# A change to a kernel

A Trainium2 kernel in Tile. Each change is traced through the code before it is run; then its result is given, and at the end why.

## The inputs

From the reference program:

~~~python
kernel_name = 'mk_gnn_resnorm_d1_gnn_r8_62d724'
~~~

The reference program's inputs, by name, type and shape:

~~~text
x: float32 [8192, 256]
src: int32 [131072]
dst: int32 [131072]
edge_attr_64: float32 [131072, 64]
L0_gnn_w_e: float32 [64, 256]
L0_gnn_b_e: float32 [256]
L0_gnn_w1: float32 [256, 256]
L0_gnn_b1: float32 [256]
L0_gnn_w2: float32 [256, 256]
L0_gnn_b2: float32 [256]
L0_gnn_bn1_g: float32 [256]
L0_gnn_bn1_b: float32 [256]
L0_gnn_in_w: float32 [768, 256]
L0_gnn_in_b: float32 [768]
L0_gnn_out_w: float32 [256, 256]
L0_gnn_out_b: float32 [256]
L0_gnn_bn2_g: float32 [256]
L0_gnn_bn2_b: float32 [256]
L0_gnn_m_w1: float32 [256, 512]
L0_gnn_m_b1: float32 [512]
L0_gnn_m_w2: float32 [512, 256]
L0_gnn_m_b2: float32 [256]
L0_gnn_bn3_g: float32 [256]
L0_gnn_bn3_b: float32 [256]
~~~

## The kernel

This version passes the check below.

~~~python
from contextlib import ExitStack
import concourse.bass as bass
import concourse.tile as tile
from concourse import mybir
from concourse.bass import ds
from concourse.masks import make_identity
from concourse._compat import with_exitstack
FP = mybir.dt.float32
I32 = mybir.dt.int32
AF = mybir.ActivationFunctionType
ALU = mybir.AluOpType
AX = mybir.AxisListType
PSUM = bass.MemoryType.PSUM
DRAM = bass.MemoryType.DRAM
PE = mybir.EngineType.PE
P = 128
N, C, E, ED, H, NPG = 8192, 256, 131072, 64, 4, 32
DH = C // H
KC = C // P
BE = 1024
NB = E // BE
NH = 4
WN = P // NH
TJ = BE // NH // P
TB = NH * TJ
QR = 32
EQ = P // QR
NPB = N // NB
WB = 160
WL = 48
CH = 512
NCH = N // CH
BPC = NB // NCH
TN = CH // P
GT = P // NPG
NX = 20
ND = 2
NV = 26
TAIL = 104
SHARE = 0.42
AGG_ROWS = N + 2 * P
TE = 8
RS = 1.0 / (1.0 + 1e-5) ** 0.5
LN_EPS = 1e-5
REST = -1.0
PAUSE = -2.0
def slack(b):
    p = min(max(0.5, b / NB), (b + 1) / NB) if b < NB // 2 else max(min(0.5, (b + 1) / NB), b / NB)
    return min(WL, -8 * (-(2 + 2 * WL * (p * (1 - p)) ** 0.5) // 8))
SLACK = [int(slack(b)) for b in range(NB)]
def first_node(b):
    return b * NPB - SLACK[b]
def window(b):
    return NPB + 2 * SLACK[b]
VECS = ["b1", "b2", "bn1_g", "bn1_b", "in_b", "out_b", "bn2_g", "bn2_b", "m_b1", "m_b2", "bn3_g", "bn3_b"]
@with_exitstack
def gnn_kernel(ctx: ExitStack, tc: tile.TileContext, x, src, dst, edge_attr, w, out):
    nc = tc.nc
    const = ctx.enter_context(tc.tile_pool(name="const", bufs=1))
    dram = ctx.enter_context(tc.tile_pool(name="dram", bufs=1, space=DRAM))
    srcd = const.tile([P, ND * NH, TJ], I32, name="srcd")
    for b in range(ND):
        for m in range(EQ):
            (nc.sync, nc.scalar)[m % 2].dma_start(
                srcd[m * QR : (m + 1) * QR, b * NH : (b + 1) * NH, :],
                src[b * BE : (b + 1) * BE].rearrange("(g j r m) -> m r g j", j=TJ, r=QR, m=EQ)[m],
            )
    ident = const.tile([P, P], FP, name="ident")
    make_identity(nc, ident)
    iota_n = const.tile([P, WB], FP, name="iota_n")
    nc.gpsimd.iota(iota_n, pattern=[[1, WB]], base=0, channel_multiplier=0, allow_small_or_imprecise_dtypes=True)
    iota_p = const.tile([P, 1], FP, name="iota_p")
    nc.gpsimd.iota(iota_p, pattern=[[0, 1]], base=0, channel_multiplier=1, allow_small_or_imprecise_dtypes=True)
    eps_t = const.tile([P, 1], FP, name="eps_t")
    nc.vector.memset(eps_t, LN_EPS)
    sel = const.tile([P, P], FP, name="sel")
    nc.vector.memset(sel, 0.0)
    for h in range(2):
        nc.vector.memset(sel[h * ED : h * ED + 1, :], 1.0)
    xb = dram.tile([N, C], FP, name="xb")
    agg = dram.tile([AGG_ROWS, C], FP, name="agg")
    srci = const.tile([P, NB, TB], I32, name="srci")
    rel = const.tile([P, NB, TB], FP, name="rel")
    wrow = const.tile([P, NB], FP, name="wrow")
    width = const.tile([1, 1], I32, name="width")
    we = const.tile([P, C], FP, name="we")
    be = const.tile([P, C], FP, name="be")
    w1 = const.tile([P, KC, C], FP, name="w1")
    w2 = const.tile([P, KC, C], FP, name="w2")
    mw1 = const.tile([P, KC, 2 * C], FP, name="mw1")
    mw2 = const.tile([P, 2 * KC, C], FP, name="mw2")
    inT = const.tile([P, KC, 3 * C], FP, name="inT")
    outT = const.tile([P, KC, C], FP, name="outT")
    nrows = sum(w[v].shape[0] // P for v in VECS)
    vec = const.tile([P, nrows], FP, name="vec")
    col = {}
    r = 0
    for v in VECS:
        n = w[v].shape[0] // P
        col[v] = (r, n)
        r += n
    def v_(name, i=0, n=1):
        return vec[:, col[name][0] + i : col[name][0] + i + n]
    bd = const.tile([P, TN, H, GT, NPG], FP, name="bd")
    s1 = const.tile([P, KC], FP, name="s1")
    s2 = const.tile([P, KC], FP, name="s2")
    s3 = const.tile([P, KC], FP, name="s3")
    s12 = const.tile([P, KC], FP, name="s12")
    cA = const.tile([P, KC], FP, name="cA")
    c3 = const.tile([P, KC], FP, name="c3")
    fast = ExitStack()
    epool = fast.enter_context(tc.tile_pool(name="edge", bufs=1))
    npool = fast.enter_context(tc.tile_pool(name="node", bufs=1))
    pps = fast.enter_context(tc.tile_pool(name="fast_ps", bufs=1, space=PSUM))
    def bank():
        return pps.tile([P, CH], FP, name="at", tag="at", bufs=3)
    def bank2():
        return pps.tile([P, 2, CH], FP, name="pe", tag="pe", bufs=2)
    xs_of = {}
    def gather(b):
        xs = epool.tile([P, NH, TJ, C], FP, name="xs", tag="xs", bufs=4)
        for h in range(NH):
            for j in range(TJ):
                idx = srcd[:, b * NH + h, j : j + 1] if b < ND else srci[:, b, h * TJ + j : h * TJ + j + 1]
                nc.gpsimd.indirect_dma_start(
                    out=xs[:, h, j, :],
                    out_offset=None,
                    in_=x if b < NX else xb[:, :],
                    in_offset=bass.IndirectOffsetOnAxis(ap=idx, axis=0),
                )
        xs_of[b] = xs
    ea_of = {}
    def load_edges(b):
        ea = ea_of[b] = epool.tile([P, QR + NH * EQ * ED], FP, name="ea", tag="ea", bufs=2)
        for j in range(TJ):
            for i in range(ED // QR):
                p0, c0 = j * ED + i * QR, (1 - i) * QR
                nc.sync.dma_start(
                    ea[p0 : p0 + QR, c0 : c0 + NH * EQ * ED].rearrange("r (g d) -> r g d", g=NH),
                    edge_attr[b * BE : (b + 1) * BE, :].rearrange("(g j r m) d -> j r g (m d)", j=TJ, r=QR, m=EQ)[j],
                )
    gather(0)
    gather(1)
    eaT_of, spots = {}, []
    def between():
        for do in spots:
            do()
    def edge_transpose(b):
        ea = ea_of.pop(b)
        eaT = eaT_of[b] = epool.tile([P, NH * EQ, QR], FP, name="eaT", tag="eaT", bufs=2)
        nc.vector.transpose(eaT, ea[:, QR:].rearrange("p (g d) -> p g d", d=ED)[:, :, :QR])
    pe_of, msg_of, oh_of, pw_of, newest = {}, {}, {}, {}, {}
    def edge_products(b, pairs=range(0, NH, 2)):
        eaT = eaT_of[b].rearrange("p (h m) r -> p h (m r)", h=NH)
        for h in pairs:
            pe = bank2().rearrange("p i (u c) -> p i u c", u=2)
            half = [slice(i * ED, (i + 1) * ED) for i in range(2)]
            if b < NX:
                for i, rows in enumerate(half):
                    nc.tensor.matmul(
                        pe[:, i], sel[rows, :], be[rows, None, :].to_broadcast([ED, 2, C]), start=True, stop=False, skip_group_check=True
                    )
            for u in range(2):
                for i, rows in enumerate(half):
                    nc.tensor.matmul(
                        pe[:, i, u, :], eaT[rows, h + u], we[rows, :], start=(b >= NX), stop=True, skip_group_check=True
                    )
            pe_of[b, h] = pe
    def next_edges(b):
        if b < NB:
            edge_transpose(b)
        if b + 2 < NB:
            load_edges(b + 2)
    def edge_messages(b, pairs=range(0, NH, 2)):
        xs = xs_of[b]
        if b not in msg_of:
            msg_of[b] = epool.tile([P, NH, TJ, C], FP, name="msg", tag="msg", bufs=3)
        msg = msg_of[b]
        n = 2 if b < NB - 1 else 1
        for h in pairs:
            pe = pe_of.pop((b, h))
            for u in range(0, 2, n):
                hs = slice(h + u, h + u + n)
                for js in [slice(0, TJ)] if n == 2 or h + u < NH - 1 else [slice(j, j + 1) for j in range(TJ)]:
                    nc.vector.tensor_add(
                        msg[:, hs, js].rearrange("p u i c -> p i u c"), pe[:, js, u : u + n, :],
                        xs[:, hs, js].rearrange("p u i c -> p i u c"),
                    )
                    nc.scalar.activation(msg[:, hs, js], msg[:, hs, js], AF.Relu)
        between()
    def edge_hot(b):
        oh = oh_of[b] = epool.tile([P, TB, WN], FP, name="oh", tag="oh", bufs=2)
        for t0 in range(0, TB, TB // 2):
            ts = slice(t0, t0 + TB // 2)
            nc.vector.tensor_tensor(
                oh[:, ts],
                iota_n[:, None, :WN].to_broadcast([P, TB // 2, WN]),
                rel[:, b, ts, None].to_broadcast([P, TB // 2, WN]),
                ALU.is_equal,
            )
    def group_sums(pw, i, b, turns):
        for h, j in turns:
            nc.tensor.matmul(
                pw[h * WN : (h + 1) * WN, i, :], oh_of[b][:, h * TJ + j, :], msg_of[b][:, h, j, :],
                start=(j == 0), stop=(j == TJ - 1), skip_group_check=True,
            )
    def some_sums(b, groups):
        if b not in pw_of:
            pw_of[b] = pps.tile([P, 2, C], FP, name="pw", tag="pw", bufs=1)
        group_sums(pw_of[b], 0, b, [(h, j) for h in groups for j in range(TJ)])
    def edge_sums(blocks):
        n = len(blocks)
        pw = pw_of.pop(blocks[0], None)
        if pw is None:
            pw = pps.tile([P, 2, C], FP, name="pw", tag="pw", bufs=1)
            for i, b in enumerate(blocks):
                group_sums(pw, i, b, [(h, j) for j in range(TJ) for h in range(NH)])
        ws = epool.tile([P, 2, C], FP, name="ws", tag="ws", bufs=2)
        newest["ws"] = nc.scalar.copy(ws[:, :n], pw[:, :n]).ins
        oh2 = epool.tile([P, 2, WB], FP, name="oh2", tag="oh2")
        for i, b in enumerate(blocks):
            wn = window(b)
            nc.vector.tensor_scalar(oh2[:, i, :wn], iota_n[:, :wn], wrow[:, b : b + 1], None, ALU.is_equal)
        return blocks, ws, oh2
    def edge_place(blocks, ws, oh2):
        l2 = pps.tile([P, KC, C], FP, name="l2", tag="pw", bufs=1)
        last = len(blocks) - 1
        n = first_node(blocks[0])
        for i, b in enumerate(blocks):
            at, wn = first_node(b) - n, window(b)
            for k in range(KC):
                nc.tensor.matmul(
                    l2[:, k, at : at + wn], ws[:, i, k * P : (k + 1) * P], oh2[:, i, :wn],
                    start=(i == 0 and k == 0), stop=(i == last), skip_group_check=True,
                )
        end = max(first_node(b) + window(b) for b in blocks)
        for c in range(max(n, 0) // CH, (min(end, N) - 1) // CH + 1):
            assert chunk[c]["v"]
            a, z = max(n, c * CH), min(end, (c + 1) * CH)
            xT = chunk[c]["xT"][:, :, a - c * CH : z - c * CH]
            newest["xT"] = nc.vector.tensor_add(xT, l2[:, :, a - n : z - n], xT).ins
    chunk = [{} for _ in range(NCH)]
    stated = [True]
    def load_nodes(n0, st, pool):
        xn = st["xn"] = pool.tile([P, TN, C], FP, name="xn", tag="xn", bufs=4)
        nc.sync.dma_start(xn, x[ds(n0, CH), :].rearrange("(t p) c -> p t c", p=P))
    with tc.tile_pool(name="setup", bufs=1) as sp:
        srci_r = npool.tile([P, BE], I32, name="srci_r", tag="y")
        nc.sync.dma_start(srci_r, src.rearrange("(s e) -> s e", s=NB))
        load_edges(0)
        dsti_r = npool.tile([P, BE], I32, name="dsti_r", tag="h1")
        for h in range(2):
            nc.sync.dma_start(we[h * ED : (h + 1) * ED, :], w["w_e"])
        load_edges(1)
        nc.sync.dma_start(be, w["b_e"][None, :].to_broadcast([P, C]))
        nc.sync.dma_start(dsti_r, dst.rearrange("(s e) -> s e", s=NB))
        in_r = npool.tile([P, 3 * KC, C], FP, name="in_r", tag="m1")
        out_r = npool.tile([P, KC, C], FP, name="out_r", tag="vn")
        vec_r = npool.tile([nrows, P], FP, name="vec_r", tag="pr")
        for v in VECS:
            r, n = col[v]
            nc.sync.dma_start(vec_r[r : r + n, :], w[v].rearrange("(r p) -> r p", p=P))
        nc.sync.dma_start(in_r, w["in_w"].rearrange("(o p) c -> p o c", p=P))
        load_nodes(0, chunk[0], npool)
        nc.sync.dma_start(out_r, w["out_w"].rearrange("(o p) c -> p o c", p=P))
        load_nodes(CH, chunk[1], npool)
        srcf = npool.tile([P, NH * TJ, EQ, QR], FP, name="srcf", tag="zT")
        nc.vector.tensor_copy(srcf, srci_r.rearrange("s (t r m) -> s t m r", r=QR, m=EQ))
        for h in range(NH):
            ps = bank()[:, : TJ * NB].rearrange("p (j s) -> p j s", j=TJ)
            for j in range(TJ):
                nc.tensor.transpose(ps[:, j, :], srcf[:, h * TJ + j].rearrange("s m r -> s (m r)"), ident)
            nc.vector.tensor_copy(srci[:, :, h * TJ : (h + 1) * TJ].rearrange("p s j -> p j s"), ps)
        for b in range(2):
            edge_transpose(b)
            load_edges(b + 2)
        edge_products(0)
        next_edges(2)
        edge_messages(0)
        nc.vector.memset(bd, 0.0)
        def turned(rows, cols, no):
            for o in range(no):
                ps = bank()[:, : KC * P].rearrange("p (k n) -> p k n", k=KC)
                for k in range(KC):
                    nc.tensor.transpose(ps[:, k, :], rows[:, o, k * P : (k + 1) * P], ident)
                nc.scalar.copy(cols[:, :, o * P : (o + 1) * P], ps)
        turned(in_r, inT, 3 * KC)
        ps = bank()[:, :nrows]
        nc.tensor.transpose(ps, vec_r, ident[:nrows, :nrows])
        nc.vector.tensor_copy(vec, ps)
        for s, g in ((s1, "bn1_g"), (s2, "bn2_g"), (s3, "bn3_g")):
            nc.vector.tensor_scalar(s, v_(g, 0, KC), RS, None, ALU.mult)
        nc.vector.tensor_add(s12, s1, s2)
        t1 = sp.tile([P, KC], FP, name="t1")
        t2 = sp.tile([P, KC], FP, name="t2")
        nc.vector.tensor_mul(t1, s1, v_("b2", 0, KC))
        nc.vector.tensor_mul(t2, s2, v_("out_b", 0, KC))
        nc.vector.tensor_add(t1, t1, v_("bn1_b", 0, KC))
        nc.vector.tensor_add(t2, t2, v_("bn2_b", 0, KC))
        nc.vector.tensor_add(cA, t1, t2)
        t3 = sp.tile([P, KC], FP, name="t3")
        nc.vector.tensor_mul(t3, s3, v_("m_b2", 0, KC))
        nc.vector.tensor_add(c3, t3, v_("bn3_b", 0, KC))
        turned(out_r, outT, KC)
        dstf = npool.tile([P, NH * TJ, EQ, QR], FP, name="dstf", tag="oT")
        nc.vector.tensor_copy(dstf, dsti_r.rearrange("s (t r m) -> s t m r", r=QR, m=EQ))
        dst3 = dstf.rearrange("s (h j) m r -> s h (j m r)", j=TJ)
        lo = sp.tile([P, NH], FP, name="lo")
        hi = sp.tile([P, NH], FP, name="hi")
        nc.vector.tensor_reduce(lo, dst3, AX.X, ALU.min)
        nc.vector.tensor_reduce(hi, dst3, AX.X, ALU.max)
        for h in range(NH):
            nc.vector.tensor_scalar(dst3[:, h], dst3[:, h], lo[:, h : h + 1], None, ALU.subtract)
        for h in range(NH):
            ps = bank()[:, : TJ * NB].rearrange("p (j s) -> p j s", j=TJ)
            for j in range(TJ):
                nc.tensor.transpose(ps[:, j, :], dstf[:, h * TJ + j].rearrange("s m r -> s (m r)"), ident)
            nc.vector.tensor_copy(rel[:, :, h * TJ : (h + 1) * TJ].rearrange("p s j -> p j s"), ps)
        base = sp.tile([P, 1], FP, name="base")
        top = sp.tile([P, 1], FP, name="top")
        wide_by = sp.tile([P, 1], FP, name="wide_by")
        ups = [b for b in range(1, NB) if SLACK[b] != SLACK[b - 1]]
        assert all(abs(SLACK[b] - SLACK[b - 1]) == 8 for b in ups)
        fell = [b for b in ups if SLACK[b] < SLACK[b - 1]]
        nc.vector.tensor_scalar(wide_by, iota_p, float(ups[0]), None, ALU.is_ge)
        for b in ups[1:]:
            nc.vector.scalar_tensor_tensor(
                wide_by, iota_p, float(b), wide_by, op0=ALU.is_lt if b in fell else ALU.is_ge, op1=ALU.add
            )
        nc.vector.tensor_scalar(wide_by, wide_by, 8.0, float(SLACK[0] - 8 * len(fell)), ALU.mult, ALU.add)
        nc.vector.tensor_scalar(base, iota_p, float(NPB), wide_by, ALU.mult, ALU.subtract)
        nc.vector.tensor_scalar(top, iota_p, float(NPB), wide_by, ALU.mult, ALU.add)
        over = sp.tile([P, 3, NH], FP, name="over")
        nc.vector.tensor_sub(over[:, 0, :], hi, lo)
        nc.vector.tensor_scalar(over[:, 0, :], over[:, 0, :], float(WN - 1), None, ALU.subtract)
        nc.vector.tensor_scalar(lo, lo, base, None, ALU.subtract)
        nc.vector.tensor_scalar(over[:, 1, :], lo, -1.0, None, ALU.mult)
        nc.vector.tensor_scalar(over[:, 2, :], hi, top, float(NPB - 1), ALU.subtract, ALU.subtract)
        worst = sp.tile([P, 1], FP, name="worst")
        nc.vector.tensor_reduce(worst, over.rearrange("p a h -> p (a h)"), AX.X, ALU.max)
        lo2 = npool.tile([P, NH, WN], FP, name="lo2", tag="qk")
        nc.vector.tensor_copy(lo2, lo[:, :, None].to_broadcast([P, NH, WN]))
        iota_w = sp.tile([P, 1], FP, name="iota_w")
        nc.vector.tensor_copy(iota_w, iota_p)
        for h in range(1, NH):
            step = sp.tile([P, 1], FP, name="step", tag="step", bufs=2)
            nc.vector.tensor_scalar(step, iota_p, float(h * WN), float(-WN), ALU.is_ge, ALU.mult)
            nc.vector.tensor_add(iota_w, iota_w, step)
        ps = bank()[:, : 2 * NB].rearrange("p (i s) -> p i s", i=2)
        nc.tensor.transpose(ps[:, 0, :], lo2.rearrange("p h n -> p (h n)"), ident)
        nc.tensor.transpose(ps[:, 1, :], worst.to_broadcast([P, P]), ident)
        nc.vector.tensor_scalar(wrow, ps[:, 0, :], iota_w, None, ALU.add)
        widthf = sp.tile([1, 1], FP, name="widthf")
        nc.vector.tensor_reduce(widthf, ps[0:1, 1, :], AX.X, ALU.max)
        nc.vector.tensor_scalar(widthf, widthf, 0.0, None, ALU.max)
        nc.vector.tensor_copy(width, widthf)
    def attention_front(n0, st, pool, bank):
        if "xn" not in st:
            load_nodes(n0, st, pool)
            yield REST
        xn = st["xn"]
        xT = st["xT"] = pool.tile([P, KC, CH], FP, name="xT", tag="xT", bufs=4)
        hA = st["hA"] = pool.tile([P, KC, CH], FP, name="hA", tag="hA", bufs=4)
        for k in range(KC):
            ps = bank()
            for t in range(TN):
                nc.tensor.transpose(ps[:, t * P : (t + 1) * P], xn[:, t, k * P : (k + 1) * P], ident)
            nc.scalar.copy(xT[:, k, :], ps)
            nc.scalar.activation(
                hA[:, k, :], xT[:, k, :], AF.Identity, scale=s12[:, k : k + 1], bias=cA[:, k : k + 1]
            )
        yield 0.9
        qk = st["qk"] = pool.tile([P, 2 * KC, CH], FP, name="qk", tag="qk")
        for o in range(2 * KC):
            ps = bank()
            for k in range(KC):
                nc.tensor.matmul(
                    ps, inT[:, k, o * P : (o + 1) * P], xT[:, k, :], start=(k == 0), stop=(k == KC - 1)
                )
            nc.scalar.activation(qk[:, o, :], ps, AF.Identity, bias=v_("in_b", o))
            st["front"] = o == 2 * KC - 1
            yield 1.7
    def attention_back(st, pool, bank, bank2):
        xT, hA, qk = st["xT"], st["hA"], st["qk"]
        vn = pool.tile([P, TN, C], FP, name="vn", tag="vn")
        for t0 in range(0, TN, 2):
            ps = bank()
            for t in range(t0, t0 + 2):
                for k in range(KC):
                    nc.tensor.matmul(
                        ps[:, (t - t0) * C : (t - t0 + 1) * C],
                        xT[:, k, t * P : (t + 1) * P],
                        inT[:, k, 2 * C :],
                        start=(k == 0),
                        stop=(k == KC - 1),
                    )
            nc.vector.tensor_copy(vn[:, t0 : t0 + 2, :].rearrange("p t c -> p (t c)"), ps)
            st["v"] = t0 + 2 == TN
            yield 1.7
        pr = pool.tile([P, TN, H, NPG], FP, name="pr", tag="pr")
        for hh in range(H // 2):
            two = bank2()
            for t in range(TN):
                for s in range(2):
                    a = t * P
                    nc.tensor.matmul(
                        two[:, s, a : a + P],
                        qk[s * DH : (s + 1) * DH, hh, a : a + P],
                        qk[s * DH : (s + 1) * DH, KC + hh, a : a + P],
                        start=True,
                        stop=True,
                    )
            two4 = two.rearrange("p s (t k) -> p s t k", t=TN)
            for g in range(GT):
                q = slice(g * NPG, (g + 1) * NPG)
                nc.scalar.copy(pr[q, :, 2 * hh : 2 * hh + 2, :].rearrange("p t s k -> p s t k"), two4[q, :, :, q])
        st["scores"] = True
        yield 1.8
        prf = pr.rearrange("p t h k -> p (t h k)")
        pr3 = pr.rearrange("p t h k -> p (t h) k")
        mx = pool.tile([P, TN * H], FP, name="mx", tag="mx")
        nc.vector.tensor_reduce(mx, pr3, AX.X, ALU.max)
        parts = [slice(a, a + H) for a in range(0, TN * H, H)]
        for q in parts:
            nc.vector.tensor_sub(pr3[:, q], pr3[:, q], mx[:, q, None].to_broadcast([P, H, NPG]))
        nc.scalar.activation(prf, prf, AF.Exp, scale=1.0 / DH**0.5)
        yield PAUSE if stated[0] else 0.0
        sm = pool.tile([P, TN * H], FP, name="sm", tag="sm")
        nc.vector.tensor_reduce(sm, pr3, AX.X, ALU.add)
        nc.vector.reciprocal(sm, sm)
        for q in parts:
            nc.vector.tensor_mul(pr3[:, q], pr3[:, q], sm[:, q, None].to_broadcast([P, H, NPG]))
        for g in range(GT):
            q = slice(g * NPG, (g + 1) * NPG)
            nc.vector.transpose(bd[q, :, :, g, :].rearrange("p t h q -> p (t h) q"), pr3[q])
        yield REST
        oT = pool.tile([P, KC, CH], FP, name="oT", tag="oT")
        for k in range(KC):
            ps = bank()
            for t in range(TN):
                for s in range(2):
                    h = 2 * k + s
                    nc.tensor.matmul(
                        ps[s * DH : (s + 1) * DH, t * P : (t + 1) * P],
                        vn[:, t, h * DH : (h + 1) * DH],
                        bd[:, t, h].rearrange("p g q -> p (g q)"),
                        start=True,
                        stop=True,
                    )
            nc.scalar.activation(oT[:, k, :], ps, AF.Identity, bias=v_("in_b", 2 * KC + k))
        yield 1.8
        for o in range(KC):
            ps = bank()
            for k in range(KC):
                nc.tensor.matmul(
                    ps, outT[:, k, o * P : (o + 1) * P], oT[:, k, :], start=(k == 0), stop=(k == KC - 1)
                )
            nc.vector.scalar_tensor_tensor(
                hA[:, o, :], ps, s2[:, o : o + 1], hA[:, o, :], op0=ALU.mult, op1=ALU.add
            )
            st["done"] = o == KC - 1
            yield 1.7
    def dense(n0, st, pool, bank, a=0, z=CH, own=("h1", "m1", "zT", "y", "")):
        assert st["done"]
        w, cs = z - a, slice(a, z)
        tiles = [(t // P, min(P, w - t)) for t in range(0, w, P)]
        whole, nt, part = w // P, len(tiles), w / CH
        groups = ([(P, slice(0, whole))] if whole else []) + ([(w % P, slice(whole, nt))] if w % P else [])
        xr = st["xn"][:, a // P : a // P + nt, :]
        tT, hA = st["xT"][:, :, cs], st["hA"][:, :, cs]
        def layer(wt, nk, o, act):
            ps = bank()[:, :w]
            for k in range(nk):
                nc.tensor.matmul(
                    ps, wt[:, k, o * P : (o + 1) * P], act[:, k, :], start=(k == 0), stop=(k == nk - 1)
                )
            return ps
        h1 = pool.tile([P, KC, w], FP, name="h1", tag=own[0])
        for o in range(KC):
            newest["relu"] = nc.scalar.activation(h1[:, o, :], layer(w1, KC, o, tT), AF.Relu, bias=v_("b1", o)).ins
            yield 1.7 * part
        for o in range(KC):
            newest["dense"] = nc.vector.scalar_tensor_tensor(
                hA[:, o, :], layer(w2, KC, o, h1), s1[:, o : o + 1], hA[:, o, :], op0=ALU.mult, op1=ALU.add
            ).ins
            yield 1.7 * part
        m1 = pool.tile([P, 2 * KC, w], FP, name="m1", tag=own[1])
        for o in range(2 * KC):
            newest["relu"] = nc.scalar.activation(m1[:, o, :], layer(mw1, KC, o, hA), AF.Relu, bias=v_("m_b1", o)).ins
            yield 1.7 * part
        zT = pool.tile([P, KC, w], FP, name="zT", tag=own[2])
        for o in range(KC):
            nc.scalar.activation(
                zT[:, o, :], hA[:, o, :], AF.Identity, scale=s3[:, o : o + 1], bias=c3[:, o : o + 1]
            )
        y = pool.tile([P, nt, C], FP, name="y", tag=own[3])
        st6 = pool.tile([P, TN, 6], FP, name="st", tag="st" + own[4])
        mv = pool.tile([P, TN, 2], FP, name="mv", tag="mv" + own[4])
        for o in range(KC):
            newest["dense"] = nc.vector.scalar_tensor_tensor(
                zT[:, o, :], layer(mw2, 2 * KC, o, m1), s3[:, o : o + 1], zT[:, o, :], op0=ALU.mult, op1=ALU.add
            ).ins
            yield 3.4 * part
        for t2 in range(0, nt, 2):
            n2 = min(2, nt - t2)
            ps = bank()[:, : n2 * C].rearrange("p (t c) -> p t c", t=n2)
            for t, wt in tiles[t2 : t2 + n2]:
                for k in range(KC):
                    nc.tensor.transpose(
                        ps[:wt, t - t2, k * P : (k + 1) * P], zT[:, k, t * P : t * P + wt], ident
                    )
            for wt, ts in groups:
                lo, hi = max(ts.start, t2), min(ts.stop, t2 + n2)
                if lo < hi:
                    nc.vector.tensor_add(y[:wt, lo:hi, :], ps[:wt, lo - t2 : hi - t2, :], xr[:wt, lo:hi, :])
        for t, wt in tiles:
            nc.vector.bn_stats(st6[:wt, t, :], y[:wt, t, :])
            nc.vector.bn_aggr(mv[:wt, t, :], st6[:wt, t, :])
        rstd = pool.tile([P, TN], FP, name="rstd", tag="rstd" + own[4])
        for wt, ts in groups:
            nc.scalar.activation(rstd[:wt, ts], mv[:wt, ts, 1], AF.Sqrt, bias=eps_t[:wt])
        st["dense"] = z == CH
        yield 0.9 * part
        for wt, ts in groups:
            nc.vector.reciprocal(rstd[:wt, ts], rstd[:wt, ts])
        for t, wt in tiles:
            nc.vector.tensor_scalar(
                y[:wt, t, :], y[:wt, t, :], mv[:wt, t, 0:1], rstd[:wt, t : t + 1], ALU.subtract, ALU.mult
            )
        for wt, ts in groups:
            n = wt * (ts.stop - ts.start)
            nc.sync.dma_start(
                out[ds(n0 + a + ts.start * P, n), :].rearrange("(t p) c -> p t c", p=wt), y[:wt, ts, :]
            )
        yield 0.0
    xp_of = {}
    steps = [[("m1", 0, 2), ("y", 2, 1)], [("h1", 3, 1), ("zT", 4, 1)], [("m1", 5, 2), ("y", 7, 1)],
             [("h1", 8, 1), ("zT", 9, 1)], [("m1", 10, 2), ("y", 12, 1)], [("h1", 13, 1), ("zT", 14, 1)],
             [("y", 15, 1)]]
    def rows(ap, c, n):
        return ap[c * CH : (c + n) * CH, :].rearrange("(p t) c -> p t c", p=P)
    def copy_load(i):
        for tag, c, n in steps[i] if i < len(steps) else []:
            xp = xp_of[c] = npool.tile([P, n * TN, C], FP, name="xp", tag=tag)
            nc.sync.dma_start(xp, rows(x, c, n))
    def copy_stream(i):
        for _, c, n in steps[i] if 0 <= i < len(steps) else []:
            xp = xp_of[c]
            for r in range(n * TN):
                nc.vector.tensor_add(xp[:, r, :], xp[:, r, :], be)
                if r == n * TN - 1:
                    nc.sync.dma_start(rows(xb, c, n), xp)
                    xp_of.pop(c)
                yield
    copying = [iter(())]
    def copy_some(n=1):
        for _ in range(n):
            next(copying[0], None)
    class Work:
        def __init__(self, n):
            self.streams = [[] for _ in range(n)]
            self.rest, self.turn, self.owed = [0] * n, 0, 0.0
            self.at, self.placed_at = [0.0] * n, 0.0
            self.paced_from, self.paced_to, self.seen, self.credit = 1e9, 0.0, 0.0, 0.0
        def add(self, stream, ready, gen):
            self.streams[stream].append((ready, gen))
        def may(self, i):
            s = self.streams[i]
            return s and not self.rest[i] and s[0][0]()
        def run(self, us):
            self.owed += us
            n = len(self.streams)
            self.rest = [max(r - 1, 0) for r in self.rest]
            while self.owed > 0:
                turns = [i % n for i in range(self.turn, self.turn + n)]
                i = next((i for i in turns if self.may(i)), None)
                if i is None:
                    break
                t = next(self.streams[i][0][1], None)
                if t is None:
                    self.streams[i].pop(0)
                elif t in (REST, PAUSE):
                    self.rest[i] = 2 if t == REST else 1
                else:
                    self.owed -= t
                    self.turn = (i + 1) % n
                    if t > 0:
                        between()
            self.owed = min(self.owed, 2.0)
        def step(self, t, until):
            if self.paced_from <= t < self.paced_to:
                self.credit += SHARE * (t - max(self.seen, self.paced_from))
                self.seen = t
                if self.credit < -0.02:
                    return min(until, t - self.credit / SHARE)
            n = len(self.streams)
            for i in [k % n for k in range(self.turn, self.turn + n)]:
                while self.streams[i] and self.streams[i][0][0]() and t >= self.at[i]:
                    d = next(self.streams[i][0][1], None)
                    if d is None:
                        self.streams[i].pop(0)
                        self.at[i] = max(self.at[i], self.placed_at)
                    elif d == REST:
                        self.at[i] = t + 6.0
                    elif d > 0:
                        t += d
                        if self.paced_from <= t:
                            self.credit -= d
                        self.at[i], self.turn = t + 0.5, (i + 1) % n
                        return t
            later = [a for a, q in zip(self.at, self.streams) if q and q[0][0]() and a > t]
            return min([until, *later])
        def finish(self):
            while any(self.streams):
                self.run(1e9)
    BACK, FRONT, DENSE, DENSE2 = range(4)
    work = Work(4)
    PER = 5.1
    PER_X = 4.2
    OTHER = ("vn", "qk", "oT", "pr", "o")
    placed = -1
    with tc.manual_schedule(engines={PE}):
        def last_of(c, z=CH):
            return max(b for b in range(NB) if first_node(b) < c * CH + z)
        def summed(c, z=CH):
            last = last_of(c, z)
            return lambda: placed >= last and chunk[c].get("done") and not xp_of and b > 2
        for c in range(NCH):
            st, before, same = chunk[c], chunk[c - 1], chunk[c - 4]
            front = attention_front(c * CH, st, npool, bank)
            if c < 2:
                next(front)
            work.add(
                FRONT,
                lambda c=c, b=before, s=same: (c < 1 or b.get("scores"))
                and (c < 4 or s.get("dense")),
                front,
            )
            work.add(BACK, lambda s=st: s.get("front"), attention_back(st, npool, bank, bank2))
            if c < NCH - 2:
                work.add(DENSE, summed(c), dense(c * CH, st, npool, bank))
        for i, c, a, z in (
            (DENSE2, NCH - 2, 0, CH // 2), (DENSE, NCH - 2, CH // 2, 3 * P), (DENSE, NCH - 2, 3 * P, CH),
            (DENSE2, NCH - 1, 0, P),
            (DENSE, NCH - 1, P, 2 * P), (DENSE2, NCH - 1, 2 * P, 3 * P), (DENSE, NCH - 1, 3 * P, CH),
        ):
            d = dense(c * CH, chunk[c], npool, bank, a, z, *([OTHER] if i == DENSE2 else []))
            ready = summed(c, z)
            if i == DENSE2:
                ready = lambda r=ready: r() and chunk[NCH - 1].get("done")
            work.add(i, ready, d)
        spots.append(copy_some)
        early = ExitStack()
        early.enter_context(tc.manual_schedule(engines={mybir.EngineType.DVE, mybir.EngineType.Activation}))
        sums, waiting = None, []
        b = 0
        while b < TAIL:
            if b == NV:
                early.close()
                stated[0] = False
            blocks, per = range(b, b + 2), 2 * (PER_X if b < NX else PER)
            copying[0] = copy_stream(b // 2 - 1)
            for i in blocks:
                if i + 2 < NB:
                    gather(i + 2)
                if 4 <= i < 8:
                    wt, name = ((w1, "w1"), (w2, "w2"), (mw1, "m_w1"), (mw2, "m_w2"))[i - 4]
                    nc.sync.dma_start(wt, w[name].rearrange("(k p) m -> p k m", p=P))
            if b:
                edge_products(b)
                edge_messages(b)
                next_edges(b + 2)
            if waiting:
                sums = edge_sums(waiting)
            waiting = list(blocks)
            if not stated[0]:
                work.run(0.2 * per)
            edge_products(b + 1)
            edge_messages(b + 1)
            next_edges(b + 3)
            if stated[0]:
                for i in blocks:
                    edge_hot(i)
                    copy_some(2)
            work.run((0.3 if stated[0] else 0.1) * per)
            copy_load(b // 2)
            if sums:
                edge_place(*sums)
                placed, sums = sums[0][-1], None
            work.run(0.2 * per)
            if not stated[0]:
                for i in blocks:
                    edge_hot(i)
            work.run(0.5 * per)
            copy_some(4 * TN)
            b += 2
        came = [7.9 + 10.035 * (i + 1) for i in range(NB)]
        t, l = came[b - 2] + 20, b - 2
        p, m, s = [b, 0], [b, 0], [b - 2, 0]
        added = dict(((i, k), came[i] - 1.2 + 2.5 * k) for i in range(b) for k in range(2))
        summed_at, bank_free = {}, t
        work.at = [t] * len(work.streams)
        work.paced_from, work.paced_to = came[115], came[124]
        def onward(at):
            at[:] = [at[0] + at[1], 1 - at[1]]
        while l < NB:
            times = [1e9] * 4
            if l < s[0]:
                times[0] = summed_at[l] + 0.7
            elif tuple(s) < tuple(m):
                i, k = s
                times[1] = max(added[i, k] + 1.2, bank_free)
                if i == NB - 1:
                    times[1] = max(came[i] + (0.2, 1.0)[k], bank_free)
            if p[0] < NB and (p[0] - 1, p[1]) < tuple(m):
                times[2] = added[p[0] - 1, p[1]]
            if tuple(m) < tuple(p):
                times[3] = came[m[0]] - 2.5 * (1 - m[1])
            if t >= times[0]:
                edge_place(*sums)
                placed = l
                t += 0.6
                bank_free = work.placed_at = t + 0.7
                l += 1
            elif t >= times[1]:
                i, k = s
                last = range(NH - 1, NH) if i == NB - 1 else range(NH // 2, NH)
                some_sums(i, last if k else range(last.start))
                t += 0.14 * TJ * (len(last) if k else last.start)
                if k:
                    sums = edge_sums([i])
                    summed_at[i] = t
                onward(s)
            elif t >= times[3]:
                with ExitStack() as behind:
                    for i in newest.values():
                        behind.enter_context(tc.issue_after(i))
                    edge_messages(m[0], (2 * m[1],))
                added[tuple(m)] = max(t, came[m[0]] - 2.5 * (1 - m[1])) + 1.3
                onward(m)
            elif t >= times[2]:
                i, k = p
                if not k and i + 2 < NB:
                    gather(i + 2)
                edge_products(i, (2 * k,))
                if k:
                    next_edges(i + 2)
                else:
                    edge_hot(i)
                t += 1.0
                onward(p)
            elif l == s[0] - 1 == NB - 1:
                t = times[0]
            else:
                t = work.step(t, min(times))
        work.finish()
    fast.close()
    wide = nc.values_load(width[0:1, 0:1])
    with tc.If(wide > 0):
        with tc.tile_pool(name="gen", bufs=1) as pool, tc.tile_pool(name="gen_ps", bufs=1, space=PSUM) as ps_pool:
            iota_g = pool.tile([P, P], FP, name="iota_g")
            nc.vector.tensor_copy(iota_g, iota_n[:, :P])
            before = pool.tile([P, P], FP, name="before")
            nc.vector.tensor_scalar(before, iota_g, iota_p, None, ALU.is_lt)
            spare = pool.tile([P, 1], FP, name="spare")
            nc.vector.tensor_scalar(spare, iota_p, float(AGG_ROWS - P), None, ALU.add)
            zeros = pool.tile([P, C], FP, name="zeros")
            nc.vector.memset(zeros, 0.0)
            nc.sync.dma_start(
                agg.rearrange("(p r) c -> p r c", p=P), zeros[:, None, :].to_broadcast([P, AGG_ROWS // P, C])
            )
            with tc.For_i(0, E, P * TE) as e0:
                ea = pool.tile([P, TE, ED], FP, name="gea")
                nc.sync.dma_start(ea, edge_attr[ds(e0, P * TE), :].rearrange("(p j) d -> p j d", j=TE))
                si = pool.tile([P, TE], I32, name="gsi")
                nc.sync.dma_start(si, src[ds(e0, P * TE)].rearrange("(p j) -> p j", j=TE))
                di = pool.tile([P, TE], I32, name="gdi")
                nc.sync.dma_start(di, dst[ds(e0, P * TE)].rearrange("(p j) -> p j", j=TE))
                df = pool.tile([P, TE], FP, name="gdf")
                nc.vector.tensor_copy(df, di)
                xs = pool.tile([P, TE, C], FP, name="gxs")
                for j in range(TE):
                    nc.gpsimd.indirect_dma_start(
                        out=xs[:, j, :],
                        out_offset=None,
                        in_=xb[:, :],
                        in_offset=bass.IndirectOffsetOnAxis(ap=si[:, j : j + 1], axis=0),
                    )
                for j in range(TE):
                    tp = ps_pool.tile([ED, P], FP, name="gtp", bufs=1)
                    nc.tensor.transpose(tp, ea[:, j, :], ident)
                    et = pool.tile([ED, P], FP, name="get", bufs=2)
                    nc.scalar.copy(et, tp)
                    pe = ps_pool.tile([P, C], FP, name="gpe", bufs=2)
                    nc.tensor.matmul(pe, et, we[:ED, :], start=True, stop=True)
                    msg = pool.tile([P, C], FP, name="gmsg", bufs=2)
                    nc.vector.tensor_add(msg, pe, xs[:, j, :])
                    nc.scalar.activation(msg, msg, AF.Relu)
                    d = df[:, j : j + 1]
                    pt = ps_pool.tile([P, P], FP, name="gpt", bufs=1)
                    nc.tensor.transpose(pt, d.to_broadcast([P, P]), ident)
                    same = pool.tile([P, P], FP, name="gsame", bufs=2)
                    nc.vector.tensor_scalar(same, pt, d, None, ALU.is_equal)
                    pw = ps_pool.tile([P, C], FP, name="gpw", bufs=2)
                    nc.tensor.matmul(pw, same, msg, start=True, stop=True)
                    ws = pool.tile([P, C], FP, name="gws", bufs=2)
                    nc.vector.tensor_copy(ws, pw)
                    dup = pool.tile([P, 4], FP, name="gdup", bufs=2)
                    scr = pool.tile([P, P], FP, name="gscr", bufs=2)
                    nc.vector.scalar_tensor_tensor(
                        scr, same, 1.0, before, op0=ALU.mult, op1=ALU.mult, accum_out=dup[:, 0:1]
                    )
                    nc.vector.tensor_scalar(dup[:, 1:2], dup[:, 0:1], 0.0, None, ALU.is_gt)
                    nc.vector.tensor_sub(dup[:, 2:3], spare, d)
                    nc.vector.tensor_mul(dup[:, 3:4], dup[:, 1:2], dup[:, 2:3])
                    wi = pool.tile([P, 1], I32, name="gwi", bufs=2)
                    nc.vector.tensor_add(wi, dup[:, 3:4], d)
                    nc.gpsimd.indirect_dma_start(
                        out=agg[:, :],
                        out_offset=bass.IndirectOffsetOnAxis(ap=wi[:, :1], axis=0),
                        in_=ws,
                        in_offset=None,
                        compute_op=ALU.add,
                    )
        with tc.tile_pool(name="gfin", bufs=1) as pool, tc.tile_pool(name="gfin_ps", bufs=1, space=PSUM) as ps_pool:
            def gbank():
                return ps_pool.tile([P, CH], FP, name="gat", tag="gat", bufs=4)
            def gbank2():
                return ps_pool.tile([P, 2, CH], FP, name="gat2", tag="gat2", bufs=2)
            with tc.For_i(0, N, CH) as n0:
                st = {}
                for _ in attention_front(n0, st, pool, gbank):
                    pass
                for _ in attention_back(st, pool, gbank, gbank2):
                    pass
                tn = pool.tile([P, TN, C], FP, name="tn")
                nc.sync.dma_start(tn, agg[ds(n0, CH), :].rearrange("(t p) c -> p t c", p=P))
                for k in range(KC):
                    ps = gbank()
                    for t in range(TN):
                        nc.tensor.transpose(ps[:, t * P : (t + 1) * P], tn[:, t, k * P : (k + 1) * P], ident)
                    nc.vector.tensor_add(st["xT"][:, k, :], ps, st["xT"][:, k, :])
                for _ in dense(n0, st, pool, gbank):
                    pass
_WEIGHTS = ["w_e", "b_e", "w1", "b1", "w2", "b2", "bn1_g", "bn1_b", "in_w", "in_b", "out_w", "out_b",
            "bn2_g", "bn2_b", "m_w1", "m_b1", "m_w2", "m_b2", "bn3_g", "bn3_b"]
_INS = ["x", "src", "dst", "edge_attr_64"] + [f"L0_gnn_{n}" for n in _WEIGHTS]
def kernel(**inputs):
    import numpy as _np
    import concourse.bacc as _bacc
    from concourse.bass_utils import run_bass_kernel_spmd as _run
    nc = _bacc.Bacc("TRN2", target_bir_lowering=False, num_devices=1)
    arrays, args = {}, {}
    for name in _INS:
        a = _np.ascontiguousarray(inputs[name])
        arrays[f"in_{name}_dram"] = a
        args[name] = nc.dram_tensor(
            f"in_{name}_dram", a.shape, mybir.dt.from_np(a.dtype), kind="ExternalInput"
        ).ap()
    out = nc.dram_tensor("out_0_dram", (N, C), FP, kind="ExternalOutput").ap()
    with tile.TileContext(nc) as tc:
        gnn_kernel(
            tc, args["x"], args["src"], args["dst"], args["edge_attr_64"],
            {n: args[f"L0_gnn_{n}"] for n in _WEIGHTS}, out,
        )
    r = _run(nc, [arrays], core_ids=[0])
    return r.results[0]["out_0_dram"]
~~~

## The check

Each version is built for the chip and then run in the instruction-level simulator with its race detector on. The run must end, and the outputs must be finite and agree with the reference within bounds. A version can fail by a data race, a semaphore race, a deadlock, NaN or inf, wrong values, a read of memory that it has not written, or a refusal by the build. The simulator fills memory that was never written with NaN and refuses most reads of bytes that still belong to an earlier tile. Tile gives a tile its slot at its first write; tiles of one tag take their slots in the order in which the code first writes them, while other ready work may be reordered; a deadlock over slots is found when the kernel is built. The race detector takes semaphore waits and drains, with what follows from them, as order. Queue order serves between TensorE's matmuls and transposes, except in the row-tile case below; on another engine it does not order a compute instruction's write after an earlier compute instruction's read, whatever the distance. It also counts as data races, when nothing orders them, two engines on one PSUM bank and 32-partition quadrant, reads included; two matmuls from different row tiles of one tiling mode into one bank and quadrant; and two Pool instructions in which different Q7 cores both read or both write the same 16 partitions, the cores being counted from each operand's start partition. A wait on an engine's compute instruction covers its earlier compute instructions. Most reads of SBUF or PSUM bytes last written under another tensor's name are refused, padding included.

## Change 1, to the kernel above

~~~diff
--- before.py
+++ after.py
@@ -108,6 +108,8 @@
     s12 = const.tile([P, KC], FP, name="s12")
     cA = const.tile([P, KC], FP, name="cA")
     c3 = const.tile([P, KC], FP, name="c3")
+    diag = const.tile([P, KC, P], FP, name="diag")
+    c3row = const.tile([P, C], FP, name="c3row")
     fast = ExitStack()
     epool = fast.enter_context(tc.tile_pool(name="edge", bufs=1))
     npool = fast.enter_context(tc.tile_pool(name="node", bufs=1))
@@ -497,9 +499,7 @@
         st6 = pool.tile([P, TN, 6], FP, name="st", tag="st" + own[4])
         mv = pool.tile([P, TN, 2], FP, name="mv", tag="mv" + own[4])
         for o in range(KC):
-            newest["dense"] = nc.vector.scalar_tensor_tensor(
-                zT[:, o, :], layer(mw2, 2 * KC, o, m1), s3[:, o : o + 1], zT[:, o, :], op0=ALU.mult, op1=ALU.add
-            ).ins
+            newest["dense"] = nc.vector.tensor_add(zT[:, o, :], layer(mw2, 2 * KC, o, m1), zT[:, o, :]).ins
             yield 3.4 * part
         for t2 in range(0, nt, 2):
             n2 = min(2, nt - t2)
@@ -532,6 +532,67 @@
             nc.sync.dma_start(
                 out[ds(n0 + a + ts.start * P, n), :].rearrange("(t p) c -> p t c", p=wt), y[:wt, ts, :]
             )
+        yield 0.0
+    def dense_rows(n0, st, pool, bank, a, own=("h1", "m1", "zT", "y", ""), ahead=False):
+        assert st["done"]
+        cs = slice(a, a + P)
+        xT, hA = st["xT"][:, :, cs], st["hA"][:, :, cs]
+        y = pool.tile([P, C], FP, name="y", tag=own[3])
+        st6 = pool.tile([P, 6], FP, name="st", tag="st" + own[4])
+        mv = pool.tile([P, 2], FP, name="mv", tag="mv" + own[4])
+        rstd = pool.tile([P, 1], FP, name="rstd", tag="rstd" + own[4])
+        nc.vector.tensor_add(y, st["xn"][:, a // P, :], c3row)
+        def sum_of_x():
+            ps = bank()[:, :C]
+            nc.tensor.matmul(ps, ident, y, start=True, stop=False, skip_group_check=True)
+            return ps
+        def layer(wt, nk, outs, act):
+            ps = [bank()[:, :P] for _ in outs]
+            for k in range(nk):
+                for i, o in enumerate(outs):
+                    nc.tensor.matmul(
+                        ps[i], wt[:, k, o * P : (o + 1) * P], act[:, k, :], start=(k == 0), stop=(k == nk - 1)
+                    )
+            return zip(outs, ps)
+        if ahead:
+            out_ps = sum_of_x()
+            yield 0.45
+        h1 = pool.tile([P, KC, P], FP, name="h1", tag=own[0])
+        for o in range(KC):
+            for _, ps in layer(w1, KC, [o], xT):
+                newest["relu"] = nc.scalar.activation(h1[:, o, :], ps, AF.Relu, bias=v_("b1", o)).ins
+            yield 0.45
+        for o, ps in layer(w2, KC, range(KC), h1):
+            newest["dense"] = nc.vector.scalar_tensor_tensor(
+                hA[:, o, :], ps, s1[:, o : o + 1], hA[:, o, :], op0=ALU.mult, op1=ALU.add
+            ).ins
+        yield 0.9
+        m1 = pool.tile([P, 2 * KC, P], FP, name="m1", tag=own[1])
+        for o0 in range(0, 2 * KC, 2):
+            for o, ps in layer(mw1, KC, range(o0, o0 + 2), hA):
+                newest["relu"] = nc.scalar.activation(m1[:, o, :], ps, AF.Relu, bias=v_("m_b1", o)).ins
+            yield 0.9
+        if not ahead:
+            out_ps = sum_of_x()
+        for k in range(KC):
+            nc.tensor.matmul(
+                out_ps[:, k * P : (k + 1) * P], hA[:, k, :], diag[:, k, :], start=False, stop=False,
+                skip_group_check=True,
+            )
+        yield 0.45 if ahead else 0.9
+        for k in range(2 * KC):
+            nc.tensor.matmul(
+                out_ps, m1[:, k, :], mw2[:, k, :], start=False, stop=(k == 2 * KC - 1), skip_group_check=True
+            )
+            if k == KC - 1:
+                yield 0.9
+        nc.vector.bn_stats(st6, out_ps)
+        nc.vector.bn_aggr(mv, st6)
+        nc.scalar.activation(rstd, mv[:, 1:2], AF.Sqrt, bias=eps_t)
+        yield 0.9
+        nc.vector.reciprocal(rstd, rstd)
+        nc.vector.tensor_scalar(y, out_ps, mv[:, 0:1], rstd, ALU.subtract, ALU.mult)
+        nc.sync.dma_start(out[ds(n0 + a, P), :], y)
         yield 0.0
     xp_of = {}
     steps = [[("m1", 0, 2), ("y", 2, 1)], [("h1", 3, 1), ("zT", 4, 1)], [("m1", 5, 2), ("y", 7, 1)],
@@ -639,12 +700,31 @@
             work.add(BACK, lambda s=st: s.get("front"), attention_back(st, npool, bank, bank2))
             if c < NCH - 2:
                 work.add(DENSE, summed(c), dense(c * CH, st, npool, bank))
+        def banks_of_last():
+            one = bank2()
+            yield one[:, 0]
+            yield bank()
+            yield bank()
+            two = bank2()
+            yield bank()
+            yield two[:, 0]
+            yield two[:, 1]
+            yield one[:, 1]
+            yield bank()
+            yield bank()
+        last_banks = banks_of_last()
         for i, c, a, z in (
             (DENSE2, NCH - 2, 0, CH // 2), (DENSE, NCH - 2, CH // 2, 3 * P), (DENSE, NCH - 2, 3 * P, CH),
             (DENSE2, NCH - 1, 0, P),
             (DENSE, NCH - 1, P, 2 * P), (DENSE2, NCH - 1, 2 * P, 3 * P), (DENSE, NCH - 1, 3 * P, CH),
         ):
-            d = dense(c * CH, chunk[c], npool, bank, a, z, *([OTHER] if i == DENSE2 else []))
+            own = [OTHER] if i == DENSE2 else []
+            if c < NCH - 1:
+                d = dense(c * CH, chunk[c], npool, bank, a, z, *own)
+            elif z < CH:
+                d = dense_rows(c * CH, chunk[c], npool, bank, a, *own)
+            else:
+                d = last_part = dense_rows(c * CH, chunk[c], npool, lambda: next(last_banks), a, ahead=True)
             ready = summed(c, z)
             if i == DENSE2:
                 ready = lambda r=ready: r() and chunk[NCH - 1].get("done")
@@ -666,6 +746,17 @@
                 if 4 <= i < 8:
                     wt, name = ((w1, "w1"), (w2, "w2"), (mw1, "m_w1"), (mw2, "m_w2"))[i - 4]
                     nc.sync.dma_start(wt, w[name].rearrange("(k p) m -> p k m", p=P))
+            if b == 12:
+                ps = bank()[:, : 2 * C].rearrange("p (i c) -> p i c", i=2)
+                for i, cols in enumerate((s3, c3)):
+                    for k in range(KC):
+                        nc.tensor.transpose(
+                            ps[:, i, k * P : (k + 1) * P], cols[:, k : k + 1].to_broadcast([P, P]), ident
+                        )
+                nc.vector.tensor_mul(mw2, mw2, ps[:, 0, None, :].to_broadcast([P, 2 * KC, C]))
+                nc.vector.tensor_copy(c3row, ps[:, 1, :])
+                for k in range(KC):
+                    nc.vector.tensor_scalar(diag[:, k], ident, s3[:, k : k + 1], None, ALU.mult)
             if b:
                 edge_products(b)
                 edge_messages(b)
@@ -730,6 +821,8 @@
                 if k:
                     sums = edge_sums([i])
                     summed_at[i] = t
+                elif i == NB - 1:
+                    next(last_part)
                 onward(s)
             elif t >= times[3]:
                 with ExitStack() as behind:
~~~

### Trace

1. The hunks in order.
 - Const pool: adds `diag` [P,2,128] and `c3row` [P,256], 1024 bytes per partition each.
 - `dense`: the mw2 stage becomes a plain `tensor_add` without the s3 scale.
 - New `dense_rows`: tags own[0], own[1], own[3] and st/mv/rstd, with a PSUM accumulator held across yields.
 - `banks_of_last`: a fixed bank sequence over tags "at" and "pe".
 - Part selection: the three earlier 128-row parts of chunk 15 use `dense_rows`, and the last uses it with `ahead=True`.
 - b == 12: scales `mw2` in place and writes `c3row` and `diag`.
 - The last-block branch gains `next(last_part)`.

2. Space. Old const tiles come to 41568 bytes, 43616 with the new pair. Edge pool: xs 32768, ea 8448, eaT 4096, msg 24576, oh 2048, ws 4096, oh2 1280, so 77312. Node pool: xn, xT and hA 49152; y, h1, vn, zT and oT 4096 each; m1 and qk 8192 each; pr 2048; small tiles about 450; so about 88514. Setup adds about 500. The total is about 209950 against about 208 KiB, which the Trainium skill's SBUF page gives as usable. It fits by about 3 KB. PSUM stays at 3 + 4 + 1 = 8 banks.

3. Can a `dense` read unscaled mw2? `mw2` is loaded at i = 7, in iteration b = 6. The condition in `summed` needs `not xp_of` and placed >= 8 for chunk 0 (first_node(8) < 512). At b = 10 placed becomes 9 only after `copy_load(5)` has filled `xp_of` with 13 and 14, and those are popped by `copy_stream(5)`, which starts at b = 12. So no dense starts before b = 12, where the scaling is written before any `work.run`. The general path runs later still and also sees scaled weights.

4. Values. `cols[:, k:k+1].to_broadcast([P,P])` transposed gives s3[p,k] at column k*128+p on every row. The tile is 2*256 fp32, exactly one bank. `tensor_mul(mw2, mw2, ps...)` has one PSUM input, which is legal. So zT = s3*hA + c3 + m1·(mw2·s3), equal to the old formula. In `dense_rows`, ident·y gives x + c3row, hA·diag gives s3*hA transposed to rows, and m1[:,k,:] with mw2[:,k,:] contracts the hidden dimension. The sum is the former y before the norm. `c3row` and `diag` are fully written at b = 12, before any reader.

5. Accumulation bits. `sum_of_x` writes 256 columns with start=True; the diag matmuls add to columns 0–127 and 128–255, the mw2 matmuls to all. Does another group clear these bits? Non-ahead `out_ps` owns an "at" bank. Ahead, it is one[:,0], while one[:,1] is the tile's second 2 KiB bank. No start=True falls in its bank. `bn_stats` and the final `tensor_scalar` read one PSUM tensor each, with fp32 pointer scalars.

6. The bank list. The ahead path asks for 1 (sum) + 2 (w1) + 2 (w2) + 4 (mw1) = 9 banks. The generator yields one0, bank, bank, bank, two0, two1, one1, bank, bank: nine, so no StopIteration.

7. Can `one` or `two` deadlock with edge products? At s = (127,0), m is at least (127,1), so message pair (127,0) is already written and its "pe" slot can be released. Pair (127,2) may hold the other slot. `two` is first written in the w2 layer, which needs placed >= 127, hence both messages written. Attention, the other user of `bank2`, has finished by then, as `assert st["done"]` demands. Chunk 15's front needs chunk 11 dense, reachable near block 96, leaving about 300 µs of planned time; the assert should hold.

8. The early `y`. `next(last_part)` first writes a tile of tag "y", one slot, held until the output DMA at the very end. Would an earlier DENSE part still have to first-write its `y` afterwards? That would close a cycle with the PE program order. The DENSE parts before it need placed 118, 120 and 124 (first_node(118) < 7552, first_node(120) < 7680, first_node(124) < 7936). The part at rows 128–255 becomes ready near came[124] + 4, and `dense_rows` writes `y` at its first step. About 26 µs remain to came[127] + 0.2, against 6.3 µs of planned work plus 0.5 µs gaps.
 - Is there a backlog from pacing? Between came[115] and came[124] the allowance is 0.42*90 = 38 µs. Chunk 14's four quarters take about 21 µs and chunk 15's first part about 6, with chunk 13 mostly finished unpaced since block 112. It clears.
 - DENSE2's part needing placed 126 uses OTHER tags, so its y is in "pr".

9. The held "at" bank. Non-ahead `out_ps` survives three yields while the other stream draws banks, and PE order is manual. Can three slots run out? One held accumulator plus a pair from `layer` is three. Two held accumulators mean both streams are past their layers, and a stream's tail is written before its next part begins. Slots come from a free pool, so a held one is not a forced successor. For the last part, DENSE2 may hold one while pairs take two: still three.

10. Tag reuse. OTHER tags start only with `chunk[NCH-1].get("done")`, so vn, qk and pr have no later attention writer. st/mv/rstd shapes shrink inside slots sized to the maximum. `st["dense"]`, unset by `dense_rows`, is needed only for c-4 <= 11.

11. At b = 12 PE, DVE and ACT follow code order. The transposes draw one "at" bank, no attention step holds a bank across a yield, and the DVE readers follow directly. mw2's DMA was written three iterations earlier. Nothing circular appears.

12. Weighing. Values, bits, bank counts and space close. The riskiest access is the early `y` write in `next(last_part)` with its one slot; the readiness at block 124 and the 26 µs of planned slack close it. The held `out_ps` is second, closed by 1 + 2 <= 3. The forecast is a pass, with deadlock over slots as the residual risk.

Verdict before the run: it passes the check (chance of passing: 81 in 100).

### Result

The version read memory that it had not written, or went out of bounds.

~~~text
RuntimeError: Attempt to read data for sbuf tensor msg_12155 (id: 1141) accessed memory that's potentially conflicting with
  - msg_11901 (line 179, id: 1111)
~~~

## Trying a fix

The refused read is of msg_12155 (id 1141), on bytes last written as msg_11901 (id 1111). Likely these are blocks 127 and 124, which share one of the three "msg" slots. For block NB - 1, `last` is `range(NH - 1, NH)`, so the first `some_sums` reads groups 0, 1 and 2. Group 2 is written by the second `edge_messages` pair, yet `tuple(s) < tuple(m)` admits s = (127, 0) at m = (127, 1). Only time separates them: the message is due at `came[127]`, the sums at 0.2 later, and `times[1]` is tested before `times[3]`. One `work.step` past both writes the read first. Likely the new yields of `dense_rows`, such as `yield 0.9`, moved a step there. The sums must require the second pair's code to precede them. Retiming yields would leave the order to chance, so the condition is the place.

~~~diff
--- before.py
+++ after.py
@@ -799,5 +799,5 @@
             if l < s[0]:
                 times[0] = summed_at[l] + 0.7
-            elif tuple(s) < tuple(m):
+            elif tuple(s) < tuple(m) and (s[0] < NB - 1 or m[0] == NB):
                 i, k = s
                 times[1] = max(added[i, k] + 1.2, bank_free)
~~~

`onward` takes m from (127, 1) to (128, 0), so block 127's sums now follow both message pairs; earlier blocks read only groups 0 and 1 first and keep their rule. The message branch stays reachable, so the loop ends. No space or bank is added, and both "pe" slots have their reads written before `next(last_part)`. The remaining risk is the early `y` in its one slot, should the previous DENSE part still be unfinished there; about 26 µs of planned time speak against it. Chance of passing: 83 in 100.

The patched version passed the check.

The pass confirms that block 127's first sums need the second message pair's code before them. It does not show which `work.step` overran, nor that a 0.9 yield did it; the patched version was not run on a chip. The patch cures the fault: the added condition acts for the last block alone, whose first sums read group 2, so no needed overlap is given up and the change stays whole.

## Why change 1 failed

The deciding rule comes from code and message: a matmul written before the write of its operand gets no dependency on that write, and reads whatever the slot held. Tile orders accesses by the order in which the code writes them, and here the Python loop chooses that order from planned times.

In the kernel before the change the same weak guard stood. Its planned times alone put the last pair ahead of the sums.

A chip would be harmed too: the call with k = 1 sums group 3 alone, so the stale sums of group 2 would stay.

The trace in hindsight. Step 7 stood at the spot: "At s = (127,0), m is at least (127,1), so message pair (127,0) is already written". It used this for the "pe" slots and never asked which groups the sums read at that point. `range(last.start)` is `range(3)`, while pair (127,0) covers groups 0 and 1. That mismatch alone shows the guard too weak for the last block.

`work.step` returns the advanced t without capping it at `until`, and the change alters the durations for chunk 15. The planned order therefore had to be replayed near `came[127]`, which no step did.

Step 12 ranked the wrong risk first: the early `y` write met no deadlock in the patched version. The space total of step 2 and the nine banks of step 6 recount correctly.

To carry over. When a change alters the durations that drive a planned issue order, check that each consumer's guard covers every group it reads, as in `range(3)` against message pairs of two, rather than relying on planned times.
